# A change to a kernel

A Trainium2 kernel in raw Bass. Each change is traced through the code before it is run; then its result is given, and at the end why.

## The inputs

From the reference program:

~~~python
kernel_name = 'mk_gnn_resnorm_d2_gnn_r32_673f43'
_drawn_inputs = setup_inputs
def setup_inputs(seed: int=0):
    np.random.seed(seed)
    _w = jnp.asarray
    def _rec_inputs():
        import jax
        import jax.numpy as jnp
        _gk = jax.random.key(seed)
        x = 0.5001 + 0.2887 * jax.random.normal(jax.random.fold_in(_gk, 1), (3125, 128), jnp.float32)
        _s = jax.random.randint(jax.random.fold_in(_gk, 2), (50000,), 0, 3125, jnp.int32)
        _d = jax.random.randint(jax.random.fold_in(_gk, 3), (50000,), 0, 3125, jnp.int32)
        _loop = jnp.arange(3125, dtype=jnp.int32)
        src = jnp.concatenate([_s, _d, _loop])
        dst = jnp.concatenate([_d, _s, _loop])
        _o = jnp.argsort(dst, stable=True)
        src = src[_o]
        dst = dst[_o]
        edge_type_9 = jax.random.randint(jax.random.fold_in(_gk, 12), (103125,), 0, 9, jnp.int32)
        return (x, src, dst, edge_type_9)
    x, src, dst, edge_type_9 = _rec_inputs()
    def _L0_gnn_setup():
        import jax, jax.numpy as jnp
        import numpy as np
        N_NODES = 50000
        HIDDEN = 128
        N_REL = 9
        N_LAYERS = 3
        N_EDGES = 18750
        key = jax.random.key(seed)
        k1, k2, k3, k4, k5 = jax.random.split(key, 5)
        edge_index = jax.random.randint(k1, (2, N_EDGES), 0, N_NODES, dtype=jnp.int64 if jax.config.jax_enable_x64 else jnp.int32)
        edge_type = jax.random.randint(k2, (N_EDGES,), 0, N_REL, dtype=edge_index.dtype)
        embeddings = jax.random.uniform(k3, (N_NODES, HIDDEN), dtype=jnp.float32)
        weights = jax.random.uniform(k4, (N_LAYERS, N_REL, HIDDEN, HIDDEN), dtype=jnp.float32)
        biases = jax.random.uniform(k5, (N_LAYERS, N_REL, HIDDEN), dtype=jnp.float32)
        return {'edge_index': edge_index, 'edge_type': edge_type, 'embeddings': embeddings, 'weights': weights, 'biases': biases}
    _L0_gnn_all = _L0_gnn_setup()
    _L0_gnn_in = {k: v for k, v in _L0_gnn_all.items() if k in ('weights', 'biases')}
    del _L0_gnn_all
    def _L1_gnn_setup():
        import jax, jax.numpy as jnp
        import numpy as np
        N_NODES = 1250
        N_EDGES = 20000
        D_FEAT = 128
        key = jax.random.key(seed)
        k1, k2, k3, k4 = jax.random.split(key, 4)
        x = jax.random.normal(k1, (N_NODES, D_FEAT), dtype=jnp.float32)
        beta = jax.random.uniform(k2, (1,), dtype=jnp.float32)
        row = jax.random.randint(k3, (N_EDGES,), 0, N_NODES)
        col = (row + 1 + jax.random.randint(k4, (N_EDGES,), 0, N_NODES - 1)) % N_NODES
        edge_index = jnp.stack([row, col]).astype(jnp.int64)
        return {'x': x, 'beta': beta, 'edge_index': edge_index}
    _L1_gnn_all = _L1_gnn_setup()
    _L1_gnn_in = {k: v for k, v in _L1_gnn_all.items() if k in ('beta',)}
    del _L1_gnn_all
    return {'x': x, 'src': src, 'dst': dst, 'edge_type_9': edge_type_9, 'L0_gnn_weights': _L0_gnn_in['weights'], 'L0_gnn_biases': _L0_gnn_in['biases'], 'L1_gnn_beta': _L1_gnn_in['beta']}
def setup_inputs(seed=0):
    import zlib
    import numpy as np
    out = dict(_drawn_inputs(seed))
    spreads = {}
    factors = {}
    for name, (base, spread) in spreads.items():
        noise = np.random.default_rng([zlib.crc32(name.encode()), seed]).standard_normal(out[name].shape)
        drawn = base * np.exp(spread * noise) if base else spread * noise
        out[name] = jnp.asarray(drawn.astype(out[name].dtype))
    for name, factor in factors.items():
        out[name] = (out[name] * factor).astype(out[name].dtype)
    return out
~~~

## The kernel

This version passes the check below. Parts that the changes do not touch are left out, as marked.

~~~python
from contextlib import ExitStack
import concourse.bass as bass
from concourse import mybir
F32 = mybir.dt.float32
BF16 = mybir.dt.bfloat16
F16 = mybir.dt.float16
I32 = mybir.dt.int32
I16 = mybir.dt.int16
ALU = mybir.AluOpType
ACT = mybir.ActivationFunctionType
AX = mybir.AxisListType
P = 128
U = 8
HALF = 4
RB = 102
GR = 24
# ... lines 17 to 19 left out
EPS = 1e-05
# ... lines 21 to 24 left out
def gnn_program(nc, x, src, dst, edge_type, weights, biases, beta, out):
    N, D = x.shape
    E = src.shape[0]
    L, R = weights.shape[0], weights.shape[1]
    NB = -(-N // P)
    NP = NB * P
    LAST = N - (NB - 1) * P
# ... lines 32 to 36 left out
    MB = -(-N // RB)
    NK = MB + 1
# ... lines 39 to 41 left out
    KW = NT + GR
# ... lines 43 to 45 left out
    EP = ET - CP
    HW = NT // 2
# ... lines 48 to 51 left out
    JB = 5
# ... lines 53 to 61 left out
    XU = 5
    XB = 3
    XQ = NB * XC
    assert NB % XU == 0 and RF % G3 == 0
    XN = NB // XU
    BANKS = -(-NP // 512)
    assert BANKS == 7
    WIDTH = [min(512, NP - 512 * c) for c in range(BANKS)]
    CG = NB // JB
    CW = JB * RB
    assert CG <= 8 - XB and CW <= 512 and SLOTS * RB <= 512
    CB = 10
    CR = 5
    CTURNS = -(-NT // CB)
    CQ = CTURNS * CB
    assert (L - 1) * TURNS < CTURNS < L * TURNS and CB % CR == 0 and CQ + CR < KW
# ... lines 78 to 88 stand in the diff
    absent = nc.dram_tensor("edge_absent", (NB, P, NP), BF16, kind="Internal").ap()
    with ExitStack() as ctx:
        def sb(name, shape, dt=F32):
# ... lines 92 to 98 stand in the diff
        ident = sb("ident", [P, P])
        negi = sb("negi", [P, P], BF16)
        diag = sb("diag", [P, 3 * P], BF16)
        zerob = sb("zerob", [P, 512], BF16)
        ones = sb("ones", [P, P])
        iota_w = sb("iota_w", [P, CG * P])
        iota_h = sb("iota_h", [P, CG * P], F16)
        x0st = sb("x0st", [P, X0 - 2, 3 * D])
        arrays = sb("arrays", [P, 9, KW])
        gix, b7, tab = (arrays[:, n, :].bitcast(I32) for n in (0, 2, 3))
        rowf, wide, blk, key1, key2 = (arrays[:, n, :] for n in (1, 4, 5, 6, 7))
        blkt = arrays[:, 8, :].bitcast(I32)
        endcol = sb("endcol", [P, 1])
        ends = sb("ends", [P, MB], I32)
        betab = sb("betab", [P, 1])
# ... lines 114 to 118 left out
        sm = sb("sm", [P, 11, NK])
        smi = sb("smi", [P, 2, NK], I32)
        stats = sb("stats", [P, NB, 6])
        mv = sb("mv", [P, NB, 2])
        top = sb("top", [P, NB])
        rden = sb("rden", [P, NB])
# ... lines 125 to 127 left out
        def part(words, dt=F32):
            a = region[:, used[0]:used[0] + words]
            used[0] += words
            assert used[0] <= REGION, used[0]
            return a if dt == F32 else a.bitcast(dt)
# ... lines 133 to 149 left out
        grow = part(GR * D).rearrange("p (u d) -> p u d", u=GR)
        used[0] = max(GR * D, NP)
        hA = part(NP)
        xst = part(XU * RF).rearrange("p (u w) -> p u w", u=XU)
        cl = part(CR * CG * P // 2, F16).rearrange("p (u w) -> p u w", u=CR)
        cr = part(CR * CW // 2, F16).rearrange("p (u w) -> p u w", u=CR)
        stage = part(NB * RB)
        mkst = part(NB * RB // 2, BF16)
# ... lines 158 to 173 stand in the diff
        iota_r = iota_w[:, 0:RB]
        ps = ctx.enter_context(nc.psum_tensor("ps", [P, 8, 512], F32))
        s_edges = sem("s_edges")
        s_const = sem("s_const")
        s_pool = sem("s_pool")
        s_d = sem("s_d")
        s_a = sem("s_a")
        s_t = sem("s_t")
# ... lines 182 to 197 left out
        s_xd = [sem(f"s_xd{u}") for u in range(XU)]
# ... lines 199 to 206 left out
        s_cz = sem("s_cz")
        s_cc = sem("s_cc")
        s_cm = sem("s_cm")
        s_cst = sem("s_cst")
        s_pl = sem("s_pl")
        s_un = sem("s_un")
        s_bt = sem("s_bt")
# ... lines 214 to 232 stand in the diff
        block = ctx.enter_context(nc.Block())
        def values_of(eng, a, k, most, n, least=0):
            return nc.values_load_multi_w_load_instructions(
                a[0:1, bass.ds(k * n, n)], engines=[eng.engine], min_val=least, max_val=most)[1]
        def sums_at(k):
            return nc.values_load_multi_w_load_instructions(
                blkt[0:1, bass.ds(k * SLOTS, SLOTS)], engines=[mybir.EngineType.DVE], min_val=0, max_val=(MB - 1) * RB,
                skip_runtime_bounds_check_because="blkt holds RB times a group from 0 to MB - 1, made in this program")[1]
# ... lines 241 to 244 left out
        def _(dve):
            steps = [0]
            def step(ins, mark=None):
                steps[0] += 1
                ins.then_inc(s_d, 1)
                dve.wait_ge(s_d, steps[0])
                if mark:
                    marks[mark] = steps[0]
            dve.sem_inc(s_used, GR)
            dve.sem_inc(s_put, KR)
            dve.sem_inc(s_scaled, KR)
            dve.sem_inc(s_xe, XB)
            dve.sem_inc(s_add, 2 * SLOTS)
            dve.sem_inc(s_ct, 1)
            dve.sem_inc(s_cz, CG)
            nc_ = dve
            nc_.memset(bias[:, 0:RF], 0.0)
            nc_.memset(srci[:, REST:ET], PAD_ROW)
# ... lines 263 to 268 stand in the diff
            step(nc_.tensor_scalar(posi, srci, float(ROW_MUL), None, ALU.mult))
            step(nc_.tensor_scalar(posi, posi, ROW_SHIFT, None, ALU.arith_shift_right))
            step(nc_.tensor_copy(keyb, posi))
            step(nc_.tensor_scalar(posi, posi, float(MB - 1), -float(RB), ALU.min, ALU.mult))
            step(nc_.tensor_tensor(posi, srci, posi, ALU.add))
            step(nc_.scalar_tensor_tensor(out=word, in0=typei, scalar=float(NP), in1=dsti,
                                          op0=ALU.mult, op1=ALU.add))
            step(nc_.scalar_tensor_tensor(out=word, in0=posi, scalar=float(1 << ROW_BIT), in1=word,
                                          op0=ALU.mult, op1=ALU.add))
            step(nc_.tensor_scalar(word, word, 1.0, None, ALU.add))
            for b in range(NK):
                ins = nc_.tensor_scalar(eq[:, b, :], keyb, float(b), None, ALU.is_equal)
            step(ins)
# ... lines 282 to 288 left out
            step(nc_.tensor_tensor(cnt, last, prev, ALU.subtract), "counts")
            dve.wait_ge(s_t, 2)
# ... lines 291 to 303 left out
            def place(lo, n):
                def term(b):
                    nc_.scalar_tensor_tensor(out=tmps[b % 3][:, 0:n], in0=cum[:, b, lo:lo + n],
                                             scalar=off[:, b:b + 1], in1=eq[:, b, lo:lo + n],
                                             op0=ALU.add, op1=ALU.mult).then_inc(s_d, 1)
                    steps[0] += 1
                term(0)
                for b in range(NK):
# ... lines 312 to 314 left out
                    dve.wait_ge(s_d, before)
                    nc_.tensor_tensor(pos[:, lo:lo + n], pos[:, lo:lo + n], tmps[b % 3][:, 0:n],
                                      ALU.add).then_inc(s_d, 1)
                    steps[0] += 1
                dve.wait_ge(s_d, steps[0])
# ... lines 320 to 342 left out
            for n in range(4):
                ins = nc_.tensor_copy(cols[:, 0:4 * EP].rearrange("p (t w) -> p t w", w=4)[:, :, n], parts[n])
# ... lines 345 to 362 left out
            dve.wait_ge(s_t, 3)
# ... lines 364 to 370 left out
            for n in range(2):
                nc_.tensor_copy(wide[:, n * HW:(n + 1) * HW], ps[:, n, 0:HW]).then_inc(s_d, 1)
            steps[0] += 2
            dve.wait_ge(s_d, steps[0])
            for n in range(2):
                ins = nc_.scalar_tensor_tensor(out=wide[:, n * HW:(n + 1) * HW], in0=wide[:, n * HW:(n + 1) * HW],
# ... lines 377 to 379 left out
            def one_hot(u):
                ins = nc_.tensor_scalar(oh[:, u % U, 0:RB], iota_r, rowb[:, u % GR:u % GR + 1], None, ALU.is_equal)
                if u % SLOTS == SLOTS - 1:
                    ins.then_inc(s_oh, 1)
            def put_idx(t, h):
                nc_.tensor_copy(pair[:, :, h * HALVES:(h + 1) * HALVES],
                                arrays[:, 0:2, bass.ds(t, HALVES)].bitcast(I32)).then_inc(s_idx, 1)
            def put_keys(k):
                nc_.tensor_copy(keyc[:, :, :], arrays[:, 6:8, bass.ds(k, CB)]).then_inc(s_kc, 1)
# ... lines 389 to 426 left out
            def take_tiles(l, i, cells):
# ... lines 428 to 431 left out
                for u in range(BODY):
# ... lines 433 to 449 left out
                    nc_.tensor_tensor(h, h, ps[:, 6 + n % 2, t * RB:(t + 1) * RB], ALU.add).then_inc(s_add, 1)
            for l in range(L):
                if l:
# ... lines 453 to 456 left out
                    dve.wait_ge(s_feat, XN * l)
                    for q in range(XQ):
                        b, c, u = q // XC, q % XC, q // XC % XU
                        if c == 0 and XN * (l - 1) + b // XU:
                            dve.wait_ge(s_xd[u], 16 * (XN * (l - 1) + b // XU))
                        dve.wait_ge(s_xm, XQ * (l - 1) + q + 1)
                        nc_.tensor_tensor(xst[:, u, c * G3:(c + 1) * G3], ps[:, 5 + q % XB, 0:G3],
                                          bias[:, l * RF + c * G3:l * RF + (c + 1) * G3], ALU.add).then_inc(s_xe, 1)
                        if c == 1:
                            ins = nc_.memset(hA[:, b * P:(b + 1) * P], 0.0)
                    step(ins)
                full = min(TURNS, CTURNS - TURNS * l)
                with dve.Fori(0, full) as i:
                    take_tiles(l, i, True)
                if full < TURNS:
# ... lines 472 to 478 stand in the diff
                step(ins)
            T0 = 3
# ... lines 481 to 489 stand in the diff
            step(ins)
            gather_moments()
            dev, rt = sm[:, 9, 0:NB], sm[:, 10, 0:NB]
            nc_.tensor_scalar(rt, mv[:, :, 1], float(D), None, ALU.mult)
            step(nc_.tensor_scalar(dev, mv[:, :, 1], EPS, None, ALU.add), "var0")
            dve.wait_ge(s_a, 1)
            nc_.reciprocal(mv[:, :, 1], dev)
# ... lines 497 to 592 stand in the diff
            for a, t in ((src, srci), (dst, dsti), (edge_type, typei)):
# ... lines 594 to 603 stand in the diff
                         biases[1:L].rearrange("l r f -> (l r f)").partition_broadcast(P)).then_inc(s_const, 16)
            sp.dma_start(betab[:, :], beta.partition_broadcast(P)).then_inc(s_const, 16)
            sp.wait_ge(s_d, marks["filler"])
            cells = table.rearrange("(p t) w -> p (t w)", p=P)
            sp.dma_start(cells, tab[:, 0:NT]).then_inc(s_fill, 16)
            xv = xt.rearrange("(r n) d -> n r d", r=R)
            for q in range(NB * XC):
                b, c = q // XC, q % XC
                sp.wait_ge(s_x0e, q + 1)
                sp.dma_start(xv[b * P:(b + 1) * P, 3 * c:3 * c + 3, :],
                             x0[q % X0].rearrange("p (r d) -> p r d", r=3)).then_inc(s_x0d[q % X0], 16)
            sp.wait_ge(s_d, marks["columns"])
            sp.wait_ge(s_scat, 16 * CP)
            sp.dma_start(tab[:, 0:NT], cells).then_inc(s_srt, 16)
            for l in range(1, L):
                for b in range(NB):
                    sp.wait_ge(s_xe, XB + XQ * (l - 1) + XC * (b + 1))
                    sp.dma_start(xv[b * P:(b + 1) * P, :, :],
                                 xst[:, b % XU, :].rearrange("p (r d) -> p r d", r=R)).then_inc(s_xd[b % XU], 16)
# ... lines 623 to 636 stand in the diff
                sp.dma_start(out[lo * P:hi * P, :].rearrange("(b p) d -> p b d", p=P),
                             fin[:, lo:hi, :]).then_inc(s_out, 16)
            sp.dma_start(out[(NB - 1) * P:N, :], fin[0:LAST, NB - 1, :]).then_inc(s_out, 16)
            sp.wait_ge(s_out, 16 * (XN + 1))
        @block.gpsimd
        def _(pool):
            nc_ = pool
            nc_.memset(ident[:, :], 0.0).then_inc(s_pool, 1)
            nc_.memset(ltri, 1.0).then_inc(s_pool, 1)
            nc_.memset(ones[:, :], 1.0).then_inc(s_pool, 1)
# ... lines 647 to 659 left out
            nc_.tensor_scalar(negi[:, :], ident[:, :], -1.0, None, ALU.mult).then_inc(s_pool, 1)
            nc_.tensor_copy(diag[:, P:2 * P], ident[:, :]).then_inc(s_pool, 1)
            pool.wait_ge(s_pool, 11)
            pool.sem_inc(s_pool, 1)
            pool.wait_ge(s_fill, 16)
            pool.wait_ge(s_d, marks["cells"])
# ... lines 666 to 669 left out
            for l in range(L):
# ... lines 671 to 673 left out
                else:
                    for u in range(XU):
                        pool.wait_ge(s_xd[u], 16 * XN * l)
# ... lines 677 to 687 left out
        def _(pe):
            pe.wait_ge(s_pool, 12)
            pe.wait_ge(s_const, 112)
            def count_edges():
                pe.wait_ge(s_d, marks["counts"])
                pe.matmul(ps[:, 0, 0:NK], ltri, sm[:, 1, :], start=True, stop=True).then_inc(s_t, 1)
                pe.matmul(ps[:, 1, 0:NK], ones[:, :], sm[:, 1, :], start=True, stop=True).then_inc(s_t, 1)
            def turn_nodes(c):
# ... lines 696 to 702 stand in the diff
                for c in range(XC):
                    q = b * XC + c
                    if q >= 4:
                        pe.wait_ge(s_x0e, q - 3)
                    pe.matmul(ps[:, 4 + q % 4, 0:G3], ones[:, :], bias[:, c * G3:(c + 1) * G3],
                              start=True, stop=False)
                    pe.matmul(ps[:, 4 + q % 4, 0:G3], hB[:, b * P:(b + 1) * P],
                              wsb[:, 3 * c:3 * c + 3, :].rearrange("p r d -> p (r d)"),
                              start=False, stop=True).then_inc(s_x0m, 1)
            turn_nodes(0)
            for b in range(NB):
                if b % 4 == 0 and b // 4 + 1 < BANKS:
# ... lines 715 to 719 left out
            pe.wait_ge(s_d, marks["past"])
            past_t = gix[:, 0:NT].bitcast(F32)
            for n in range(2):
                mm = pe.matmul(ps[:, 5 + n, 0:HW], ones[0:MB - 1, :], past_t[0:MB - 1, n * HW:(n + 1) * HW],
                               start=True, stop=True)
            mm.then_inc(s_t, 1)
            def turn(source, ready=None):
                for b in range(NB):
                    if ready and b % 4 == 0:
                        ready(b // 4)
                    mm = pe.transpose(ps[:, b // 4, (b % 4) * P:(b % 4 + 1) * P], source(b), ident[:, :])
                    if b % 4 == 3 or b == NB - 1:
                        mm.then_inc(s_t, 1)
            pe.wait_ge(s_d, marks["totals"])
            for c in range(4):
                pe.matmul(ps[:, c, :], zerob[:, 0:P], zerob[:, :], start=True, stop=False,
                          skip_group_check=True)
            with pe.Fori(0, EP // U) as i:
                for u in range(U):
# ... lines 739 to 741 left out
                    for d in range(2):
                        for n in range(2):
                            mm = pe.matmul(ps[:, 2 * d + n, 0:HW], oh_q[:, k, d, :],
                                           oh_s[:, k, n * HW:(n + 1) * HW], start=False, stop=False,
                                           skip_group_check=True)
                    mm.then_inc(s_put, 1)
            pe.wait_ge(s_d, marks["digits"])
            for c in range(CG):
                pe.matmul(ps[:, c, 0:CW], zerob[:, 0:P], zerob[:, 0:CW], start=True, stop=False,
                          skip_group_check=True)
            pe.matmul(ps[:, 0, 0:RB], diag[:, P:2 * P], diag[:, P:P + RB], start=False, stop=False,
                      skip_group_check=True)
            def use_tiles(l, i, cells):
                first = NT * l
                for u in range(BODY):
# ... lines 757 to 763 left out
                    for q, c in PARTS[u] if cells else ():
# ... lines 765 to 770 left out
                        mm = pe.matmul(ps[:, c, 0:CW], cl[:, q % CR, c * P:(c + 1) * P], cr[:, q % CR, :],
                                       start=False, stop=False, skip_group_check=True)
                        if c == CG - 1:
                            mm.then_inc(s_ct, 1)
            for l in range(L):
                for q in range(XQ if l else 0):
                    b, c = q // XC, q % XC
                    pe.wait_ge(s_feat, XN * (l - 1) + b // XU + 1)
                    pe.wait_ge(s_xe, XQ * (l - 1) + q + 1)
                    pe.matmul(ps[:, 5 + q % XB, 0:G3], hB[:, b * P:(b + 1) * P],
                              wsb[:, l * R + 3 * c:l * R + 3 * c + 3, :].rearrange("p r d -> p (r d)"),
# ... lines 782 to 786 left out
                    use_tiles(l, i, True)
                if full < TURNS:
                    with pe.Fori(full, TURNS) as i:
                        use_tiles(l, i, False)
            pe.wait_ge(s_cz, CG + CG * MB)
            pe.wait_ge(s_add, NT * L + 2 * SLOTS)
# ... lines 793 to 837 stand in the diff
                act.wait_ge(s_x0t, c + 1)
                n = min(4, NB - 4 * c)
                act.copy(hB[:, 4 * c * P:(4 * c + n) * P], ps[:, 2 + c % 2, 0:n * P]).then_inc(s_x0c, 1)
            copy_turned(0)
            for q in range(NB * XC):
                if q % (4 * XC) == 0 and q // (4 * XC) + 1 < BANKS:
# ... lines 844 to 847 left out
                act.copy(x0[q % X0], ps[:, 4 + q % 4, 0:G3]).then_inc(s_x0e, 1)
            with act.Fori(0, EP // U) as i:
                for u in range(U):
# ... lines 851 to 853 left out
                    act.activation(oh_q[:, k, 1, :], hot_q[:, k, :], ACT.Copy,
                                   scale=few[:, h, 4 * k + 3:4 * k + 4]).then_inc(s_scaled, 1)
            act.wait_ge(s_d, marks["ends"])
            def refill(c, b):
# ... lines 858 to 862 left out
                for lo, hi in runs:
                    ins = act.copy(ps[:, c, (lo - c * JB) * RB:(hi - c * JB) * RB], zerob[:, 0:(hi - lo) * RB])
                for j in own:
                    ins = act.copy(ps[:, c, (j - c * JB) * RB:(j - c * JB + 1) * RB], diag[:, at[j]:at[j] + RB])
                ins.then_inc(s_cz, 1)
            for b in range(MB):
# ... lines 869 to 872 left out
                for c in range(CG):
                    act.copy(stage[:, CW * c:CW * (c + 1)], ps[:, c, 0:CW]).then_inc(s_cc, 1)
# ... lines 875 to 877 left out
                    else:
                        act.sem_inc(s_cz, 1)
                act.activation(mkst, stage, ACT.Relu, bias=big[:, 0:1], scale=-BIG).then_inc(s_cm, 1)
                rows = slice(b * RB, (b + 1) * RB)
                act.wait_ge(s_cm, b + 1)
                for n, (a, t) in enumerate(((counts, stage), (absent, mkst))):
                    for c in range(CG):
                        if n or c:
                            act.wait_ge(s_cst, 16 * (2 * CG * b + CG * n + c))
                        act.dma_start(a[c * JB:(c + 1) * JB, :, rows].rearrange("j p m -> p j m"),
                                      t[:, CW * c:CW * (c + 1)].rearrange("p (j m) -> p j m", m=RB)).then_inc(s_cst, 16)
            act.wait_ge(s_d, marks["var0"])
            act.activation(sm[:, 9:11, 0:NB], sm[:, 9:11, 0:NB], ACT.Sqrt).then_inc(s_a, 1)
            act.wait_ge(s_d, marks["lengths"])
# ... lines 892 to 915 stand in the diff
    import concourse.bacc as _bacc
    from concourse import mybir as _mybir
    from concourse.bass_utils import run_bass_kernel_spmd as _run
    nc = _bacc.Bacc("TRN2", target_bir_lowering=False, num_devices=1)
    arrays, args = {}, []
    for name in _INS:
        a = _np.ascontiguousarray(inputs[name])
        arrays[f"in_{name}_dram"] = a
        args.append(nc.dram_tensor(f"in_{name}_dram", a.shape, _mybir.dt.from_np(a.dtype), kind="ExternalInput").ap())
    n, d = inputs['x'].shape
    args.append(nc.dram_tensor("out_0_dram", (n, d), _mybir.dt.float32, kind="ExternalOutput").ap())
    gnn_program(nc, *args)
    r = _run(nc, [arrays], core_ids=[0])
    return r.results[0]["out_0_dram"]
~~~

## The check

Each version is built for the chip and then run in the instruction-level simulator with its race detector on. The run must end, and the outputs must be finite and agree with the reference within bounds. A version can fail by a data race, a semaphore race, a deadlock, NaN or inf, wrong values, a read of memory that it has not written, or a refusal by the build. The simulator fills memory that was never written with NaN and refuses most reads of bytes that still belong to an earlier tile. The race detector takes semaphore waits and drains, with what follows from them, as order. Queue order serves between TensorE's matmuls and transposes, except in the row-tile case below; on another engine it does not order a compute instruction's write after an earlier compute instruction's read, whatever the distance. It also counts as data races, when nothing orders them, two engines on one PSUM bank and 32-partition quadrant, reads included; two matmuls from different row tiles of one tiling mode into one bank and quadrant; and two Pool instructions in which different Q7 cores both read or both write the same 16 partitions, the cores being counted from each operand's start partition. A wait on an engine's compute instruction covers its earlier compute instructions. Most reads of SBUF or PSUM bytes last written under another tensor's name are refused, padding included.

## Change 1, to the kernel above

~~~diff
--- before.py
+++ after.py
@@ -78,11 +78,22 @@
     PARTS = [[] for _ in range(BODY)]
     for n in range(CG * CB):
         PARTS[n * BODY // (CG * CB)].append((n // CG, n % CG))
-    SC = 448
-    SN = -(-N // SC)
-    SW = SN * SC
-    SK = NB * SN
-    assert SN == BANKS
+    BL = 3
+    SC = BL * P
+    CHUNKS = -(-NB // BL)
+    SB = [min(BL, NB - BL * c) for c in range(CHUNKS)]
+    SR = [min(P, MB * RB - P * (BL * c + n - 1)) for c, n in enumerate(SB)]
+    SW = [P * (n - 1) + w for n, w in zip(SB, SR)]
+    SK = CHUNKS * NB
+    JL = 5
+    SLICES = SK // JL
+    VW = D + 1
+    assert NB % JL == 0 and SC <= 512 and BL * VW <= 512 and SR[-1] >= LAST
+    assert all(w == P for w in SR[:-1]) and SB[-1] == 1
+    TO_TURN, TO_TOP, TO_SHIFT, LEAD = 2, 3, 5, NB + 7
+    TO_PV, TO_OUT = LEAD + 2, LEAD + 4
+    RING = 38
+    assert RING >= TO_PV + 2
     table = nc.dram_tensor("scattered_edges", (P * NT, 1), I32, kind="Internal").ap()
     xt = nc.dram_tensor("x_of_type", (R * NP, D), F32, kind="Internal").ap()
     counts = nc.dram_tensor("edge_counts", (NB, P, NP), F32, kind="Internal").ap()
@@ -92,7 +103,7 @@
             return ctx.enter_context(nc.sbuf_tensor(name, shape, dt))
         def sem(name):
             return ctx.enter_context(nc.semaphore(name))
-        nodes = sb("nodes", [P, NB, D])
+        nodes = sb("nodes", [P, NB, D + 1])
         wsb = sb("wsb", [P, L * R, D])
         bias = sb("bias", [P, L * RF])
         hB = sb("hB", [P, NP])
@@ -158,16 +169,13 @@
         used[0] = 0
         unit = part(NP).rearrange("p (b d) -> p b d", b=NB)
         used[0] = max(GR * D, NP) + NP
-        mk = part(3 * SW // 2, BF16).rearrange("p (u w) -> p u w", u=3)
-        shift = part(NP)
-        ct = part(3 * SW).rearrange("p (u w) -> p u w", u=3)
-        run = wsb[:, :, :].rearrange("p r d -> p (r d)")[:, 0:NP]
-        dacc = bias[:, 0:NP]
-        spread = unit.rearrange("p b d -> p (b d)")
-        flat = arrays[:, :, :].rearrange("p a w -> p (a w)")
-        st, se, sw = (flat[:, n * 3 * SC:(n + 1) * 3 * SC].rearrange("p (u w) -> p u w", u=3) for n in range(3))
-        ot = mk.rearrange("p u w -> p (u w)").bitcast(F32)[:, 0:NP]
-        fin = ct.rearrange("p u w -> p (u w)")[:, 0:NP].rearrange("p (b d) -> p b d", b=NB)
+        ring = part(RING * SC).rearrange("p (u w) -> p u w", u=RING)
+        mk = part(3 * JL * SC // 2, BF16).rearrange("p (u j w) -> p u j w", u=3, j=JL)
+        run = part(2 * SC).rearrange("p (u w) -> p u w", u=2)
+        shift = part(2 * SC).rearrange("p (u w) -> p u w", u=2)
+        spread = part(SC)
+        ct = arrays[:, :, :].rearrange("p a w -> p (a w)")[:, 0:3 * JL * SC].rearrange("p (u j w) -> p u j w", u=3, j=JL)
+        fin = wsb[:, :, :].rearrange("p r d -> p (r d)")[:, 0:NP].rearrange("p (b d) -> p b d", b=NB)
         ltri = oh[:, 0, :]
         spare = oh[:, 2:8, :].rearrange("p u d -> p (u d)")
         x0 = [x0st[:, q, :] for q in range(X0 - 2)] + [spare[:, 0:G3], spare[:, G3:2 * G3]]
@@ -214,19 +222,18 @@
         s_ut = sem("s_ut")
         s_mk = [sem(f"s_mk{u}") for u in range(3)]
         s_pa = sem("s_pa")
-        s_pm = sem("s_pm")
+        s_ev = sem("s_ev")
+        s_mx = sem("s_mx")
+        s_tr = sem("s_tr")
         s_dg = sem("s_dg")
         s_rp = sem("s_rp")
         s_sh = sem("s_sh")
         s_cl = [sem(f"s_cl{u}") for u in range(3)]
-        s_bp = sem("s_bp")
         s_bs = sem("s_bs")
         s_be = sem("s_be")
         s_bw = sem("s_bw")
         s_bv = sem("s_bv")
-        s_bd = sem("s_bd")
-        s_ot = sem("s_ot")
-        s_sum = sem("s_sum")
+        s_oe = sem("s_oe")
         s_res = sem("s_res")
         s_out = sem("s_out")
         marks = {}
@@ -263,6 +270,7 @@
             nc_.memset(dsti[:, REST:ET], 0)
             step(nc_.memset(typei[:, REST:ET], 0), "cleared")
             nc_.memset(zerob[:, :], 0.0)
+            nc_.memset(nodes[:, :, D:VW], 1.0)
             nc_.memset(big[:, :], BIG)
             step(nc_.memset(tab[:, 0:NT], 0), "filler")
             dve.wait_ge(s_edges, 3 * 48)
@@ -472,7 +480,7 @@
                     with dve.Fori(full, TURNS) as i:
                         take_tiles(l, i, False)
             def moments(z, b):
-                return nc_.bn_stats(stats[:, b, :], z[:, b, :])
+                return nc_.bn_stats(stats[:, b, :], z[:, b, 0:D])
             def gather_moments():
                 for b in range(NB):
                     ins = nc_.bn_aggr(mv[:, b, :], stats[:, b, :])
@@ -481,9 +489,8 @@
             for b in range(0, NB, 4):
                 n = min(4, NB - b)
                 dve.wait_ge(s_t, T0 + b // 4 + 1)
-                ins = nc_.tensor_tensor(nodes[:, b:b + n, :].rearrange("p b d -> p (b d)"),
-                                        nodes[:, b:b + n, :].rearrange("p b d -> p (b d)"),
-                                        ps[:, b // 4, 0:n * P], ALU.add)
+                ins = nc_.tensor_tensor(nodes[:, b:b + n, 0:D], nodes[:, b:b + n, 0:D],
+                                        ps[:, b // 4, 0:n * P].rearrange("p (b d) -> p b d", b=n), ALU.add)
             step(ins, "added")
             for b in range(NB):
                 ins = moments(nodes, b)
@@ -497,96 +504,123 @@
             step(nc_.reciprocal(rt, rt))
             step(nc_.tensor_tensor(rt, rt, dev, ALU.mult), "lengths")
             for b in range(NB):
-                ins = nc_.tensor_scalar(nodes[:, b, :], nodes[:, b, :], mv[:, b, 0:1], mv[:, b, 1:2],
+                ins = nc_.tensor_scalar(nodes[:, b, 0:D], nodes[:, b, 0:D], mv[:, b, 0:1], mv[:, b, 1:2],
                                         ALU.subtract, ALU.mult)
                 if b % XU == XU - 1:
                     ins.then_inc(s_pl, 1)
-            nc_.memset(run[:, SW:NP], 0.0)
-            nc_.memset(dacc[:, SW:NP], 1.0)
             for c in range(BANKS):
                 dve.wait_ge(s_ut, c + 1)
                 nc_.tensor_scalar(hA[:, 512 * c:512 * c + WIDTH[c]], hB[:, 512 * c:512 * c + WIDTH[c]], betab[:, 0:1],
                                   None, ALU.mult).then_inc(s_bt, 1)
-            def cut(a, c):
-                return a[:, c * SC:(c + 1) * SC]
-            for k in range(SK):
-                c = k % SN
-                dve.wait_ge(s_pa, k + 1)
-                if k < SN:
-                    nc_.tensor_copy(cut(run, c), ps[:, k % 8, 0:SC]).then_inc(s_pm, 1)
+            def keep_max(a):
+                c, j = divmod(a, NB)
+                w = SW[c]
+                dve.wait_ge(s_ev, a + 1)
+                best = run[:, c % 2, 0:w]
+                if j == 0:
+                    nc_.tensor_copy(best, ring[:, a % RING, 0:w]).then_inc(s_mx, 1)
                 else:
-                    dve.wait_ge(s_pm, k - SN + 1)
-                    nc_.tensor_tensor(cut(run, c), cut(run, c), ps[:, k % 8, 0:SC], ALU.max).then_inc(s_pm, 1)
-            for c in range(BANKS):
-                n = WIDTH[c] // P
-                dve.wait_ge(s_t, T0 + 14 + c + 1)
-                step(nc_.tensor_reduce(top[:, 4 * c:4 * c + n],
-                                       ps[:, c, 0:WIDTH[c]].rearrange("p (b m) -> p b m", b=n),
+                    dve.wait_ge(s_mx, a)
+                    nc_.tensor_tensor(best, best, ring[:, a % RING, 0:w], ALU.max).then_inc(s_mx, 1)
+            def find_top(c):
+                n, w = SB[c], SR[c]
+                wide_ = P if n > 1 else w
+                dve.wait_ge(s_tr, c + 1)
+                step(nc_.tensor_reduce(top[0:w, BL * c:BL * c + n],
+                                       ps[0:w, 6, 0:n * P].rearrange("p (b m) -> p b m", b=n),
                                        AX.X, ALU.max, negate=True))
-                nc_.tensor_tensor(spread[:, 512 * c:512 * c + WIDTH[c]].rearrange("p (b m) -> p b m", b=n),
-                                  ident[:, :].unsqueeze(1).to_broadcast([P, n, P]),
-                                  top[:, 4 * c:4 * c + n].unsqueeze(2).to_broadcast([P, n, P]),
+                nc_.tensor_tensor(spread[0:w, 0:n * wide_].rearrange("p (b m) -> p b m", b=n),
+                                  ident[0:w, 0:wide_].unsqueeze(1).to_broadcast([w, n, wide_]),
+                                  top[0:w, BL * c:BL * c + n].unsqueeze(2).to_broadcast([w, n, wide_]),
                                   ALU.mult).then_inc(s_dg, 1)
-            def shifted(k):
-                dve.wait_ge(s_bp, k + 1)
-                if k < SN:
-                    dve.wait_ge(s_sh, k + 1)
-                if k >= 3:
-                    dve.wait_ge(s_be, k - 2)
-                nc_.tensor_tensor(st[:, k % 3, :], ps[:, 7, 0:SC], cut(shift, k % SN), ALU.add).then_inc(s_bs, 1)
-            def weighted(k):
-                j = k // SN
-                dve.wait_ge(s_be, k + 1)
-                if k % SN == 0:
-                    dve.wait_ge(s_cl[j % 3], 16 * (j // 3 + 1))
-                if k >= 3:
-                    dve.wait_ge(s_bv, k - 2)
-                    dve.wait_ge(s_bd, k - 2)
-                nc_.scalar_tensor_tensor(out=sw[:, k % 3, :], in0=se[:, k % 3, :], scalar=1.0,
-                                         in1=cut(ct[:, j % 3, :], k % SN),
+            def shifted(b):
+                c, j = divmod(b, NB)
+                if j == 0:
+                    dve.wait_ge(s_sh, c + 1)
+                s_ = ring[:, b % RING, 0:SW[c]]
+                nc_.tensor_tensor(s_, s_, shift[:, c % 2, 0:SW[c]], ALU.add).then_inc(s_bs, 1)
+            def weighted(b):
+                c, j = divmod(b, NB)
+                k = b // JL
+                if b % JL == 0:
+                    dve.wait_ge(s_cl[k % 3], 16 * (k // 3 + 1))
+                dve.wait_ge(s_be, b + 1)
+                e = ring[:, b % RING, 0:SW[c]]
+                nc_.scalar_tensor_tensor(out=e, in0=e, scalar=1.0, in1=ct[:, k % 3, j % JL, 0:SW[c]],
                                          op0=ALU.min, op1=ALU.mult).then_inc(s_bw, 1)
-            def summed(k):
-                dve.wait_ge(s_bw, k + 1)
-                if k < SN:
-                    nc_.tensor_copy(cut(dacc, k % SN), sw[:, k % 3, :]).then_inc(s_bd, 1)
+            outs = [0]
+            def sums_of(c):
+                return ps[0:SR[c], 4 + c % 2, 0:SB[c] * VW].rearrange("p (t w) -> p t w", w=VW)
+            def finish(c, part_):
+                w, b0, n = SR[c], BL * c, SB[c]
+                if part_:
+                    dve.wait_ge(s_d, outs[0])
+                if part_ == 0:
+                    dve.wait_ge(s_bv, NB * (c + 1))
+                    ins = nc_.reciprocal(rden[0:w, b0:b0 + n], sums_of(c)[:, :, D])
+                elif part_ == 1:
+                    for t in range(n):
+                        ins = nc_.scalar_tensor_tensor(out=fin[0:w, b0 + t, :], in0=sums_of(c)[:, t, 0:D],
+                                                       scalar=rden[0:w, b0 + t:b0 + t + 1],
+                                                       in1=nodes[0:w, b0 + t, 0:D], op0=ALU.mult, op1=ALU.add)
+                    steps[0] += 1
+                    ins.then_inc(s_d, 1)
+                    outs[0] = steps[0]
+                    dve.sem_inc(s_oe, 1)
+                    return
+                elif part_ == 2:
+                    for t in range(n):
+                        ins = nc_.bn_stats(stats[0:w, b0 + t, :], fin[0:w, b0 + t, :])
+                elif part_ == 3:
+                    for t in range(n):
+                        ins = nc_.bn_aggr(mv[0:w, b0 + t, :], stats[0:w, b0 + t, :])
                 else:
-                    dve.wait_ge(s_bd, k - SN + 1)
-                    nc_.tensor_tensor(cut(dacc, k % SN), cut(dacc, k % SN), sw[:, k % 3, :],
-                                      ALU.add).then_inc(s_bd, 1)
-            for k in range(SK + 2):
-                if k < SK:
-                    shifted(k)
-                if 0 <= k - 1 < SK:
-                    weighted(k - 1)
-                if k >= 2:
-                    summed(k - 2)
-            nc_.memset(ot[:, SW:NP], 0.0).then_inc(s_sum, 1)
-            dve.wait_ge(s_t, T0 + 14 + 7 + 1)
-            step(nc_.reciprocal(rden[:, :], ps[:, 7, 0:NB]))
-            done = steps[0]
-            for i in range(XN + 1):
-                if i < XN:
-                    for b in range(i * XU, (i + 1) * XU):
-                        dve.wait_ge(s_t, T0 + 14 + 7 + 1 + b // 4 + 1)
-                        ins = nc_.scalar_tensor_tensor(out=fin[:, b, :], in0=ps[:, b // 4, b % 4 * P:(b % 4 + 1) * P],
-                                                       scalar=rden[:, b:b + 1], in1=nodes[:, b, :],
-                                                       op0=ALU.mult, op1=ALU.add)
-                    ins.then_inc(s_d, 1)
-                    steps[0] += 1
-                if i:
-                    dve.wait_ge(s_d, steps[0] - (i < XN))
-                    for b in range((i - 1) * XU, i * XU):
-                        ins = moments(fin, b)
-            step(ins)
-            gather_moments()
-            step(nc_.tensor_scalar(mv[:, :, 1], mv[:, :, 1], EPS, None, ALU.add), "var2")
+                    ins = nc_.tensor_scalar(mv[:, 0:b0 + n, 1], mv[:, 0:b0 + n, 1], EPS, None, ALU.add)
+                    marks["var2"] = steps[0] + 1
+                steps[0] += 1
+                ins.then_inc(s_d, 1)
+                outs[0] = steps[0]
+            FULL_C = CHUNKS - 1
+            for i in range(SK + LEAD + 1):
+                if 1 <= i <= SK:
+                    keep_max(i - 1)
+                c = (i - NB - TO_TOP) // NB
+                if (i - NB - TO_TOP) % NB == 0 and 0 <= c < CHUNKS:
+                    find_top(c)
+                if 0 <= i - LEAD < SK:
+                    shifted(i - LEAD)
+                if 0 <= i - LEAD - 1 < SK:
+                    weighted(i - LEAD - 1)
+                c, o = divmod(i - NB - TO_OUT, NB)
+                if 0 <= c < FULL_C and o < (5 if c == FULL_C - 1 else 4):
+                    finish(c, o)
+            def normed(b, w=P):
+                return nc_.tensor_scalar(fin[0:w, b, :], fin[0:w, b, :], mv[0:w, b, 0:1], mv[0:w, b, 1:2],
+                                         ALU.subtract, ALU.mult)
+            NF = BL * FULL_C
             dve.wait_ge(s_a, 2)
-            step(nc_.reciprocal(mv[:, :, 1], mv[:, :, 1]))
-            for b in range(NB):
-                ins = nc_.tensor_scalar(fin[:, b, :], fin[:, b, :], mv[:, b, 0:1], mv[:, b, 1:2],
-                                        ALU.subtract, ALU.mult)
+            step(nc_.reciprocal(mv[:, 0:NF, 1], mv[:, 0:NF, 1]))
+            finish(FULL_C, 0)
+            for b in range(0, 4):
+                normed(b)
+            finish(FULL_C, 1)
+            normed(4).then_inc(s_res, 1)
+            for b in range(5, 8):
+                normed(b)
+            finish(FULL_C, 2)
+            for b in range(8, 10):
+                ins = normed(b)
+            ins.then_inc(s_res, 1)
+            finish(FULL_C, 3)
+            dve.wait_ge(s_d, outs[0])
+            step(nc_.tensor_scalar(mv[:, NF:NB, 1], mv[:, NF:NB, 1], EPS, None, ALU.add), "var3")
+            for b in range(10, NF):
+                ins = normed(b)
                 if b % XU == XU - 1:
                     ins.then_inc(s_res, 1)
+            dve.wait_ge(s_a, 3)
+            step(nc_.reciprocal(mv[:, NF:NB, 1], mv[:, NF:NB, 1]))
+            normed(NF, SR[FULL_C]).then_inc(s_res, 1)
         @block.sync
         def _(sp):
             sp.wait_ge(s_d, marks["cleared"])
@@ -594,10 +628,10 @@
                 for lo, hi in ((0, 112), (112, FULL)):
                     sp.dma_start(t[lo:hi, :], a[lo * ET:hi * ET].rearrange("(p t) -> p t", t=ET)).then_inc(s_edges, 16)
                 sp.dma_start(t[FULL:P, 0:REST], a[FULL * ET:E].rearrange("(p t) -> p t", p=1)).then_inc(s_edges, 16)
-            sp.dma_start(nodes[:, 0:NB - 1, :],
+            sp.dma_start(nodes[:, 0:NB - 1, 0:D],
                          x[0:(NB - 1) * P, :].rearrange("(b p) d -> p b d", p=P)).then_inc(s_const, 16)
-            sp.dma_start(nodes[0:LAST, NB - 1, :], x[(NB - 1) * P:N, :]).then_inc(s_const, 16)
-            sp.dma_start(nodes[LAST:P, NB - 1, :], x[0:P - LAST, :]).then_inc(s_const, 16)
+            sp.dma_start(nodes[0:LAST, NB - 1, 0:D], x[(NB - 1) * P:N, :]).then_inc(s_const, 16)
+            sp.dma_start(nodes[LAST:P, NB - 1, 0:D], x[0:P - LAST, :]).then_inc(s_const, 16)
             sp.dma_start(wsb[:, :, :], weights.rearrange("l r e f -> e (l r) f")).then_inc(s_const, 16)
             sp.dma_start(bias[0:1, 0:RF], biases[0:1].rearrange("l r f -> l (r f)")).then_inc(s_const, 16)
             sp.dma_start(bias[:, RF:L * RF],
@@ -623,14 +657,31 @@
             for u in range(XU):
                 sp.wait_ge(s_xd[u], 16 * XN * (L - 1))
             sp.wait_ge(s_cst, 32 * CG * MB)
-            for j in range(NB):
-                if j >= 3:
-                    sp.wait_ge(s_pa, SN * (j - 2))
-                sp.dma_start(mk[:, j % 3, :], absent[j, :, 0:SW]).then_inc(s_mk[j % 3], 16)
-            for j in range(NB):
-                if j >= 3:
-                    sp.wait_ge(s_bw, SN * (j - 2))
-                sp.dma_start(ct[:, j % 3, :], counts[j, :, 0:SW]).then_inc(s_cl[j % 3], 16)
+            def load_absent(k):
+                if k >= 3:
+                    sp.wait_ge(s_pa, JL * (k - 2))
+                c, n = divmod(k, NB // JL)
+                sp.dma_start(mk[:, k % 3, :, 0:SW[c]],
+                             absent[JL * n:JL * n + JL, :, SC * c:SC * c + SW[c]].rearrange("j p m -> p j m"),
+                             ).then_inc(s_mk[k % 3], 16)
+            def load_counts(k):
+                if k >= 3:
+                    sp.wait_ge(s_bw, JL * (k - 2))
+                c, n = divmod(k, NB // JL)
+                sp.dma_start(ct[:, k % 3, :, 0:SW[c]],
+                             counts[JL * n:JL * n + JL, :, SC * c:SC * c + SW[c]].rearrange("j p m -> p j m"),
+                             ).then_inc(s_cl[k % 3], 16)
+            for k in range(3):
+                load_absent(k)
+            sp.wait_ge(s_d, marks["added"])
+            for k in range(3):
+                load_counts(k)
+            for k in range(3, 9):
+                load_absent(k)
+            for k in range(3, SLICES):
+                if k + 6 < SLICES:
+                    load_absent(k + 6)
+                load_counts(k)
             for i in range(XN):
                 sp.wait_ge(s_res, i + 1)
                 lo, hi = i * XU, min((i + 1) * XU, NB - 1)
@@ -696,7 +747,7 @@
                 if c >= 2:
                     pe.wait_ge(s_x0c, c - 1)
                 for b in range(4 * c, min(4 * c + 4, NB)):
-                    mm = pe.transpose(ps[:, 2 + c % 2, (b % 4) * P:(b % 4 + 1) * P], nodes[:, b, :], ident[:, :])
+                    mm = pe.transpose(ps[:, 2 + c % 2, (b % 4) * P:(b % 4 + 1) * P], nodes[:, b, 0:D], ident[:, :])
                 mm.then_inc(s_x0t, 1)
             def first_x(b):
                 pe.wait_ge(s_x0c, b // 4 + 1)
@@ -793,45 +844,53 @@
             turn(lambda b: hA[:, b * P:(b + 1) * P])
             pe.wait_ge(s_d, marks["added"])
             turn(lambda b: unit[:, b, :], lambda c: pe.wait_ge(s_un, min(XN, (4 * c + 3) // XU + 1)))
-            for k in range(SK):
-                j, c = k // SN, k % SN
-                if k < SN:
-                    pe.wait_ge(s_bt, c + 1)
-                if k >= 8:
-                    pe.wait_ge(s_pm, k - 7)
-                pe.matmul(ps[:, k % 8, 0:SC], hA[:, j * P:(j + 1) * P], hB[:, c * SC:(c + 1) * SC], start=True, stop=False)
+            def scores(a):
+                c, j = divmod(a, NB)
+                k, w = a // JL, SW[c]
                 if c == 0:
-                    pe.wait_ge(s_mk[j % 3], 16 * (j // 3 + 1))
-                pe.matmul(ps[:, k % 8, 0:SC], negi[:, :], mk[:, j % 3, c * SC:(c + 1) * SC],
+                    pe.wait_ge(s_bt, (P * j + P - 1) // 512 + 1)
+                elif a == NB:
+                    pe.wait_ge(s_bt, BANKS)
+                if a >= 4:
+                    pe.wait_ge(s_ev, a - 3)
+                pe.matmul(ps[:, a % 4, 0:w], hA[:, j * P:(j + 1) * P], hB[:, SC * c:SC * c + w], start=True, stop=False)
+                if a % JL == 0:
+                    pe.wait_ge(s_mk[k % 3], 16 * (k // 3 + 1))
+                pe.matmul(ps[:, a % 4, 0:w], negi[:, :], mk[:, k % 3, j % JL, 0:w],
                           start=False, stop=True).then_inc(s_pa, 1)
-            pe.wait_ge(s_pm, SK)
-            turn(lambda b: run[:, b * P:(b + 1) * P])
-            for c in range(BANKS):
+            def turn_max(c):
+                w = SR[c]
+                pe.wait_ge(s_mx, NB * (c + 1))
+                for t in range(SB[c]):
+                    mm = pe.transpose(ps[0:w, 6, t * P:(t + 1) * P], run[:, c % 2, t * P:t * P + w], ident[:, :])
+                mm.then_inc(s_tr, 1)
+            def spread_max(c):
                 pe.wait_ge(s_dg, c + 1)
-                pe.matmul(ps[:, c, 0:WIDTH[c]], ones[:, :], spread[:, 512 * c:512 * c + WIDTH[c]],
+                pe.matmul(ps[:, 7, 0:SW[c]], ones[0:SR[c], :], spread[0:SR[c], 0:SW[c]],
                           start=True, stop=True).then_inc(s_rp, 1)
-            for k in range(SK + 2):
-                j, c = k // SN, k % SN
-                if k < SK:
-                    if k:
-                        pe.wait_ge(s_bs, k)
-                    pe.matmul(ps[:, 7, 0:SC], hA[:, j * P:(j + 1) * P], hB[:, c * SC:(c + 1) * SC],
-                              start=True, stop=True).then_inc(s_bp, 1)
-                if k >= 2:
-                    v = k - 2
-                    j, c = v // SN, v % SN
-                    pe.wait_ge(s_bw, v + 1)
-                    if j == 0:
-                        pe.wait_ge(s_sh, c + 1)
-                    pe.matmul(ps[:, c, 0:SC], nodes[:, j, :], sw[:, v % 3, :], start=(j == 0), stop=(j == NB - 1),
-                              skip_group_check=True).then_inc(s_bv, 1)
-            pe.wait_ge(s_bs, SK)
-            pe.wait_ge(s_bd, SK)
-            for b in range(NB):
-                mm = pe.matmul(ps[:, 7, b:b + 1], dacc[:, b * P:(b + 1) * P], ones[:, 0:1], start=True, stop=True)
-            mm.then_inc(s_t, 1)
-            pe.wait_ge(s_sum, 1)
-            turn(lambda b: ot[:, b * P:(b + 1) * P], lambda c: pe.wait_ge(s_ot, min(SN, (512 * (c + 1) - 1) // SC + 1)))
+            def weigh(b):
+                c, j = divmod(b, NB)
+                w = SR[c]
+                if j == 0:
+                    if c >= 2:
+                        pe.wait_ge(s_oe, c - 1)
+                    pe.matmul(ps[0:w, 4 + c % 2, 0:SB[c] * VW], zerob[:, 0:w], zerob[:, 0:SB[c] * VW],
+                              start=True, stop=False, skip_group_check=True)
+                pe.wait_ge(s_bw, b + 1)
+                for t in range(SB[c]):
+                    mm = pe.matmul(ps[0:w, 4 + c % 2, t * VW:(t + 1) * VW], ring[:, b % RING, t * P:t * P + w],
+                                   nodes[:, j, :], start=False, stop=(j == NB - 1), skip_group_check=True)
+                mm.then_inc(s_bv, 1)
+            for i in range(SK + TO_PV):
+                if i < SK:
+                    scores(i)
+                c, o = divmod(i - NB, NB)
+                if 0 <= c < CHUNKS and o == TO_TURN:
+                    turn_max(c)
+                if 0 <= c < CHUNKS and o == TO_SHIFT:
+                    spread_max(c)
+                if i >= TO_PV:
+                    weigh(i - TO_PV)
         @block.scalar
         def _(act):
             def copy_turned(c):
@@ -892,24 +951,32 @@
             for i in range(XN):
                 act.wait_ge(s_pl, i + 1)
                 for b in range(i * XU, (i + 1) * XU):
-                    ins = act.activation(unit[:, b, :], nodes[:, b, :], ACT.Copy, scale=sm[:, 10, b:b + 1])
+                    ins = act.activation(unit[:, b, :], nodes[:, b, 0:D], ACT.Copy, scale=sm[:, 10, b:b + 1])
                 ins.then_inc(s_un, 1)
             for c in range(BANKS):
                 act.wait_ge(s_t, 3 + 7 + c + 1)
                 act.copy(hB[:, 512 * c:512 * c + WIDTH[c]], ps[:, c, 0:WIDTH[c]]).then_inc(s_ut, 1)
-            for c in range(BANKS):
-                act.wait_ge(s_rp, c + 1)
-                act.copy(shift[:, 512 * c:512 * c + WIDTH[c]], ps[:, c, 0:WIDTH[c]]).then_inc(s_sh, 1)
-            for k in range(SK):
-                act.wait_ge(s_bs, k + 1)
-                if k >= 3:
-                    act.wait_ge(s_bw, k - 2)
-                act.activation(se[:, k % 3, :], st[:, k % 3, :], ACT.Exp).then_inc(s_be, 1)
-            for c in range(SN):
-                act.wait_ge(s_bv, SK - SN + c + 1)
-                act.copy(ot[:, c * SC:(c + 1) * SC], ps[:, c, 0:SC]).then_inc(s_ot, 1)
+            for i in range(SK + LEAD):
+                if i < SK:
+                    c = i // NB
+                    act.wait_ge(s_pa, i + 1)
+                    if i >= RING:
+                        act.wait_ge(s_bv, i - RING + 1)
+                    act.copy(ring[:, i % RING, 0:SW[c]], ps[:, i % 4, 0:SW[c]]).then_inc(s_ev, 1)
+                c, o = divmod(i - NB, NB)
+                if 0 <= c < CHUNKS and o == TO_SHIFT:
+                    act.wait_ge(s_rp, c + 1)
+                    act.copy(shift[:, c % 2, 0:SW[c]], ps[:, 7, 0:SW[c]]).then_inc(s_sh, 1)
+                if i >= LEAD:
+                    b = i - LEAD
+                    e = ring[:, b % RING, 0:SW[b // NB]]
+                    act.wait_ge(s_bs, b + 1)
+                    act.activation(e, e, ACT.Exp).then_inc(s_be, 1)
+            NF = BL * (CHUNKS - 1)
             act.wait_ge(s_d, marks["var2"])
-            act.activation(mv[:, :, 1], mv[:, :, 1], ACT.Sqrt).then_inc(s_a, 1)
+            act.activation(mv[:, 0:NF, 1], mv[:, 0:NF, 1], ACT.Sqrt).then_inc(s_a, 1)
+            act.wait_ge(s_d, marks["var3"])
+            act.activation(mv[:, NF:NB, 1], mv[:, NF:NB, 1], ACT.Sqrt).then_inc(s_a, 1)
 _INS = ['x', 'src', 'dst', 'edge_type_9', 'L0_gnn_weights', 'L0_gnn_biases', 'L1_gnn_beta']
 def kernel(**inputs):
     import numpy as _np
~~~

### Trace

1. Hunks in order.
- Constants: BL=3, SC=384, CHUNKS, SB, SR, SW, SK=CHUNKS*NB, JL=5, VW=129, LEAD, TO_PV, TO_OUT, RING=38.
- `nodes` widens to D+1 columns.
- Region views: `ring`, `mk`, `run`, `shift`, `spread`; `ct` over `arrays`; `fin` over `wsb`.
- Semaphores: s_ev, s_mx, s_tr, s_oe in; s_pm, s_bp, s_bd, s_ot, s_sum out.
- DVE: memset of `nodes[:, :, D:VW]`; `keep_max`, `find_top`, `shifted`, `weighted`, `finish`, `normed`.
- SP: sliced loads of `absent` and `counts`.
- PE: `scores` (banks 0-3), `turn_max` (6), `spread_max` (7), `weigh` (4, 5).
- ACT: evacuation to `ring`, `shift` copy, Exp in place, two Sqrt.

2. Numbers. N=3125, so NB=25, NP=3200, LAST=53, RB=102, MB=31, MB*RB=3162. CHUNKS=9; SB=[3]*8+[1]. SR for c=0..7: min(128, 3162-128*(3c+2)); c=7 gives 3162-2944=218, so 128. For c=8: 3162-3072=90. SW=384 and 90. SK=225, SLICES=45, LEAD=32, TO_PV=34, TO_OUT=36; RING 38 ≥ 36. SR[-1]=90 ≥ 53, SB[-1]=1, BL*VW=387. The asserts hold.

3. Space. ring 14592 words, mk 3*5*384/2=2880, run 768, shift 768, spread 384: 19392. Base max(3072,3200)+3200=6400, total 25792 words. REGION's definition is left out. Old use: 6400 + 4704 + 3200 + 9408 = 23712 words (SW was 7*448=3136). The other views run hA to 6400, xst 5*RF=5*1152=5760 to 12160, cl 5*5*128/2=1600 to 13760, cr 5*510/2=1275 to 15035, stage 2550 to 17585, mkst 1275 to 18860. The earlier part views are left out, so REGION may be larger than any of these; growth is 2080 words over the old tail. `ct` in `arrays`: 5760 words of 9*KW; the old views used 9*448=4032. KW=NT+GR; NT is at least 103125/128=806, hence 9*830=7470, enough. `fin` needs 3200 of wsb's 27*128=3456, enough. No space fault is shown.

4. Is the column of ones ordered before its readers? `nc_.memset(nodes[:, :, D:VW], 1.0)` is early on DVE; the step after it waits s_d. PE reads `nodes[:, j, :]` in `weigh` after s_bw, which later DVE instructions raise. The SP loads touch columns 0:D only. Their destination has runs of D in a row of 129, and the source is (b p) d; three dims on each side. Closed.

5. Scores, PE a=0: c=0,j=0 waits s_bt≥1. Moving operand is hB[:,0:384], within WIDTH 512 of bank 0, but ACT wrote hB; s_bt follows DVE's wait on s_ut, so it is ordered. hA block j: j=24 waits (3199)//512+1=7. For a=25, all 7. Banks 0-3 hold the unit turn, evacuated by ACT into hB (s_ut). Does a=0 at bank 0 follow ACT's read of bank 0? s_bt≥1 implies s_ut≥1. At a=1, bank 1 is overwritten: wait is (255)//512+1=1, covering only s_ut 1. Bank 1's transposed data is read by `act.copy(hB[:, 512:1024], ps[:, 1, ...])`, signalled by s_ut=2. PE's earlier waits do not include s_ut or s_ev here: a=1, 2 and 3 are all below 4, with s_bt≥1 (j=1:255, j=2:383, j=3:511, each giving 1). So matmuls at a=1..3 write banks 1, 2 and 3 while ordered only after ACT's copy of bank 0.

6. Could another line close that? The lines between the turn and `scores` are printed: `turn(lambda b: unit...)` followed directly by `def scores`, with no wait. Is there a transitive order through s_mk? At a=0 PE waits `s_mk[0]≥16`, the `absent` load of slice 0. SP issues that after s_cst and s_xd, before `added`; nothing from ACT's hB copies. In the old code, k=1 had c=1 and waited s_bt≥2, so each bank up to 6 was covered. Now bank 1 is written on s_bt≥1. The old test was per chunk c with `pe.wait_ge(s_bt, c + 1)`; the new one is by hA block.

7. Is it real concurrency? ACT's copies run in order: bank 0 → s_ut 1, then `act.wait_ge(s_t, 3 + 7 + c + 1)`, bank 1. DVE, on s_ut=1, writes hA[0:512] and raises s_bt=1. PE finishes its own turn first (same queue). PE at a=0 runs two matmuls of 384 columns, then a=1 writes bank 1 with start=True. ACT's bank 1 copy may be under way or waiting; the DVE step of about 512 elements allows ACT's second copy to be finishing, but bank 2 and 3 copies run at about that time too. A copy of 512 costs (172+512)/1.2 = 570 ns by the Trainium skill's cycle table, while the fp32 scores may be slow. Regardless of timing, no semaphore orders ACT's reads of banks 1-3 before these writes. It is a PSUM write after read between engines, and the same bank and quadrant, where the Trainium skill says that any two engines together raise a collision.

8. Does an s_ev path close it? `scores(4)` waits s_ev≥1, and ACT raises that after all hB copies in its program; that protects a≥4 only. Bank 4 and 5 are first written by `weigh` after s_bw, bank 6 by `turn_max` after s_mx≥25, bank 7 by `spread_max`; all later than s_ev. So the gap is a=1,2,3 alone.

9. Ring reuse: a=38 overwrites slot 0 after s_bv≥1; s_bv follows s_bw and s_be, so Exp and product are past. keep_max's read of slot 0 by DVE precedes s_bw on DVE, and s_mx is waited each trip. PE at i reaches `weigh(i-34)`, so at i=38+ s_bv≥1 comes from trip 34, no cycle. Banks 0-3: s_ev at a-3 covers a-4. Fine.

10. run[c%2]: c=2,j=0 copy at a=50 rewrites slot 0 after PE's transpose of c=0 (s_tr≥1), which DVE waited in find_top(0) at i=27. Fine. shift[0] rewritten for c=2 at ACT i=80: DVE reads for c=0 ended at b=24, and ACT waited s_bs≥25 at i=56. Bank 7: spread_max(1) waits s_dg≥2; ACT's read of chunk 0 gives s_sh, waited by DVE at trip 32 before find_top(1) at i=52. Bank 6: turn_max(1) waits s_mx≥50, raised by DVE after find_top(0). Spread: rewritten at find_top(1), after PE's read at s_rp, waited by ACT before s_sh. Closed.

11. Output: bank 4 reuse waits s_oe≥c-1. s_oe is a `dve.sem_inc` issued after the stt without a wait, which the Trainium skill calls no completion signal for a sequencer-only increment. Part 1 returns with `dve.sem_inc(s_oe, 1)` directly behind `ins.then_inc(s_d, 1)`; finish part 2 waits outs, but later. So weigh of c=2 (bank 4) could be ordered against the bank-4 read only through a later path: `pe.wait_ge(s_bw, b+1)` comes after the zeroing matmul, though earlier weigh(49) waited s_bw≥50, produced at i=82 after finish(0,2) at i=63 waited s_d. That closes it transitively. For c=8, weigh(199) does the same for finish(6).

12. Ranking: the open write of banks 1-3 during the ACT copies is unordered on every schedule and is the first fault in the new phase. Step 3's hidden REGION is a lesser risk. A data race is the forecast.

Verdict before the run: it fails with a data race (chance of passing: 13 in 100).

### Result

The version failed with a data race.

~~~text
PsumBankConflict: PSUM bank conflict (core 0): PE WRITE(ps) and the earlier Activation READ(ps) both use PSUM bank 1, partitions 0-31, and nothing orders them: the earlier instruction is Activation instruction #1832 and engine PE is only synchronized with Activation instructions through #1831.
Prior Instruction I-12270 : ACT TensorCopy wait:S[s_t]>=12 out=[dt.float32@hB_set+512:[[3200, 128], [1, 512]]] in=[dt.float32@ps_set+512:[[4096, 128], [1, 512]]]  update:S[s_ut]++1
Current Instruction I-8700 :  PE Matmult wait:S[s_bt]>=1 out=[dt.float32@ps_set+512:[[4096, 128], [1, 384]]] in=[dt.float32@hB_set:[[3200, 128], [1, 384]], dt.float32@region_set+3328:[[26900, 128], [1, 128]]] start_tensor_calc=True stop_tensor_calc=False tile_size=(128, 128) tile_position=(0, 0) 
Prior Instruction Traceback:
  File 
~~~

## Trying a fix

Steps 5 to 7 found it: the message's Matmult is `scores(1)`, writing 384 columns of bank 1 on `S[s_bt]>=1`; the prior `S[s_t]>=12` copy is ACT's read of bank 1. Scores 1 to 3 must also wait for their own bank's evacuation.

~~~diff
--- before.py
+++ after.py
@@ -849,5 +849,5 @@
                 k, w = a // JL, SW[c]
                 if c == 0:
-                    pe.wait_ge(s_bt, (P * j + P - 1) // 512 + 1)
+                    pe.wait_ge(s_bt, max(min(j, 3) + 1, (P * j + P - 1) // 512 + 1))
                 elif a == NB:
                     pe.wait_ge(s_bt, BANKS)
~~~

Scores 0 to 3 now wait for `s_bt` 1 to 4, and DVE raises each only after the matching `s_ut`, so every ACT read of banks 0 to 3 comes first. From score 4 on, `s_ev` covers those reads. DVE's seven increments depend on no score, so no deadlock arises. Ring, shift, slice loads and accumulator banks recount cleanly; the remaining risk is a later fault in the new phase, such as an unprinted view sharing the region. Chance of passing: 85 in 100.

The patched version passed the check.

The run confirms that `s_bt` at a+1 for scores 1 to 3 closes the reported race, and that no later fault fails the check; the patched version was not run on a chip. The patch cures the fault. It also makes those scores wait for DVE's product into `hA`, which the bank does not need. From j=4 on it adds nothing, and no part of the change is lost.

## Why change 1 failed

The rule is that of the check and of the Trainium skill's PSUM page: two engines on one bank and quadrant collide, and the hardware does not arbitrate. Before the change `pe.wait_ge(s_bt, c + 1)` grew with the bank, so it covered ACT's copy out of each bank. On hardware the same gap permits a collision error or overwritten data; neither version was run on a chip.

The trace in hindsight. The forecast was right, and for the real cause. Steps 5 to 7 decided it. The message names bank 1; banks 2 and 3 follow by the same arithmetic, and the patched version covers all three.

Three side steps hold false details, none of which bears on the verdict. Step 8 says that bank 4 is first written "after s_bw", but the zeroing matmul in `weigh` comes before `pe.wait_ge(s_bw, b + 1)`; what orders it is the `s_ev` waits of earlier `scores` calls. Step 9 says "s_mx is waited each trip", but `keep_max` skips that wait where `j == 0`; the next trip's wait covers that read. Step 10 puts `find_top(0)` at i=27 and `find_top(1)` at i=52; with `TO_TOP` at 3 they run at 28 and 53, and the orders it draws still hold.

Recounted: 25792 words, 5760, 387 and 225 stand. Step 3 rested on left-out REGION; the run settles that it fits, since the program was built.

To carry over. When a change alters which index a wait is computed from, list for each PSUM bank the last reader of its old contents and check that the new wait value covers that reader, especially on the first trips before the ring's own reuse wait starts.
